# A change to a kernel

A Trainium2 kernel in Tile for eight cores. Each change is traced through the code before it is run; then its result is given, and at the end why.

## The inputs

From the reference program:

~~~python
kernel_name = 'mk_sandwich_d1_jaxref_r2_04111c'
~~~

The reference program's inputs, by name, type and shape, before any split over the cores:

~~~text
L0_attn_x: bfloat16 [4, 2048, 512]
L0_attn_w_in: bfloat16 [512, 1024]
L0_attn_b_in: bfloat16 [1024]
L0_attn_w_gx: bfloat16 [8, 128, 64]
L0_attn_b_gx: bfloat16 [512]
L0_attn_w_ga: bfloat16 [8, 128, 64]
L0_attn_b_ga: bfloat16 [512]
L0_attn_a_real_param: bfloat16 [512]
L0_attn_a_imag_param: bfloat16 [512]
L0_attn_w_out: bfloat16 [1024, 512]
L0_attn_b_out: bfloat16 [512]
L0_ffn_t_emb: bfloat16 [4, 512]
L0_ffn_sw1: bfloat16 [512, 1024]
L0_ffn_sb1: bfloat16 [1024]
L0_ffn_sw3: bfloat16 [512, 1024]
L0_ffn_sb3: bfloat16 [1024]
L0_ffn_sw2: bfloat16 [1024, 512]
L0_ffn_sb2: bfloat16 [512]
L0_ffn_w1: bfloat16 [8, 512, 512]
L0_ffn_b1: bfloat16 [8, 512]
L0_ffn_w2: bfloat16 [8, 512, 512]
L0_ffn_b2: bfloat16 [8, 512]
~~~

## The kernel

This version passes the check below. Lines that stand in the diff are not repeated here, as marked.

~~~python
import math
import concourse.bass as bass
import concourse.tile as tile
from concourse import mybir
from concourse.masks import make_identity
F32 = mybir.dt.float32
BF = mybir.dt.bfloat16
ALU = mybir.AluOpType
AF = mybir.ActivationFunctionType
P = 128
NB = 4
T = 256
G8 = [list(range(8))]
MAGIC = 12582912.0
FLOOR = 1e-6
RES_E = [((3 * r) % 8, (3 * r + 7) % 8) for r in range(8)]
E_RES = [sorted(r for r in range(8) if e in RES_E[r]) for e in range(8)]
def input_shard_spec():
    return {"L0_attn_x": (None, ("core_a", "core_b", "hbm"), None)}
def kernel(tc, ins, outs):
    nc = tc.nc
# ... lines 22 to 27 stand in the diff
        tc.sbuf_pool(name="wk", bufs=1) as wk,
        tc.sbuf_pool(name="wk2", bufs=2) as wk2,
        tc.tile_pool(name="dp", bufs=1, space=bass.MemoryType.DRAM) as dp,
# ... lines 31 to 73 stand in the diff
        nc.sync.dma_start(out=sw3[:], in_=ins["L0_ffn_sw3"].rearrange("(k p) n -> p k n", p=P))
        w1 = []
        for e in range(8):
            t = wp.tile([P, 4, 512], BF, name=f"w1_{e}")
            nc.sync.dma_start(out=t[:], in_=ins["L0_ffn_w1"][e].rearrange("(k p) n -> p k n", p=P))
            w1.append(t)
        b1T = wp.tile([8, 4, P], BF, name="b1T")
        for e in range(2):
            nc.sync.dma_start(out=b1T[e * 4:(e + 1) * 4], in_=ins["L0_ffn_b1"].rearrange("(i e) (m p) -> e m i p", e=2, p=P)[e])
        bD = wp.tile([9, 512], BF, name="bD")
        nc.sync.dma_start(out=bD[0:8, :], in_=ins["L0_ffn_b2"][:, :])
        nc.sync.dma_start(out=bD[8:9, :], in_=ins["L0_ffn_sb2"][:].rearrange("(o n) -> o n", o=1))
        sw2 = wp.tile([P, 8, 512], BF, name="sw2")
        nc.sync.dma_start(out=sw2[:], in_=ins["L0_ffn_sw2"].rearrange("(k p) n -> p k n", p=P))
        w2 = []
        for e in range(8):
# ... lines 90 to 185 stand in the diff
                for q2 in range(2):
                    ps = pm.tile([P, 2, T], F32, name="ps", tag="mm")
                    for j in range(2):
# ... lines 189 to 380 stand in the diff
                inc = cc.remote_dma_broadcast_einops(ev[:], ob[:], remote_sem=recv, repeat="R p h f -> S R p h f")
                cc.wait_inc(recv, inc, acquire=[ev[:]])
# ... lines 383 to 393 stand in the diff
~~~

## The check

Each version is built for the chip and then run in the instruction-level simulator with its race detector on. The run must end, and the outputs must be finite and agree with the reference within bounds. A version can fail by a data race, a semaphore race, a deadlock, NaN or inf, wrong values, a read of memory that it has not written, or a refusal by the build. The simulator fills memory that was never written with NaN and refuses most reads of bytes that still belong to an earlier tile. Tile gives a tile its slot at its first write; tiles of one tag take their slots in the order in which the code first writes them, while other ready work may be reordered; a deadlock over slots is found when the kernel is built.

## Change 1, to the kernel above

~~~diff
--- before.py
+++ after.py
@@ -22,6 +22,8 @@
     out = outs[0]
     x_d = ins["L0_attn_x"]
     pid = nc.vector.partition_id()
+    V, G, A, PE = nc.vector, nc.gpsimd, nc.scalar, nc.tensor
+    ET = mybir.EngineType
     with (
         tc.sbuf_pool(name="wp", bufs=1) as wp,
         tc.sbuf_pool(name="keep", bufs=1) as kp,
@@ -31,43 +33,43 @@
         tc.psum_pool(name="pt", bufs=1) as pt,
         tc.psum_pool(name="pm", bufs=4) as pm,
         tc.psum_pool(name="py", bufs=3) as py,
+        tc.manual_schedule(engines={ET.PE, ET.Activation, ET.DVE, ET.Pool}),
     ):
-        xa = []
-        xr = []
-        for b in range(NB):
+        xa = {}
+        def load_x(b):
             t = wk.tile([P, 2, 512], BF, name="xa", bufs=2)
-            nc.sync.dma_start(out=t[:], in_=x_d[b].rearrange("(h p) c -> p h c", p=P))
-            xa.append(t)
+            for h in range(2):
+                nc.sync.dma_start(out=t[:, h], in_=x_d[b, h * P:(h + 1) * P, :])
+            xa[b] = t
+        load_x(0)
+        w_in = wp.tile([P, 4, 1024], BF, name="w_in")
+        for k in range(4):
+            nc.sync.dma_start(out=w_in[:, k], in_=ins["L0_attn_w_in"][k * P:(k + 1) * P, :])
         prow = wp.tile([40, P], BF, name="prow")
         o = 0
         poff = {}
-        for nm, n in (("b_in", 8), ("b_gx", 4), ("b_ga", 4), ("a_real_param", 4), ("a_imag_param", 4)):
-            nc.sync.dma_start(out=prow[o:o + n, :], in_=ins["L0_attn_" + nm][:].rearrange("(m p) -> m p", p=P))
+        for nm, n in (("attn_b_in", 8), ("attn_b_gx", 4), ("attn_b_ga", 4), ("attn_a_real_param", 4),
+                      ("attn_a_imag_param", 4), ("ffn_sb1", 8), ("ffn_sb3", 8)):
+            nc.scalar.dma_start(out=prow[o:o + n, :], in_=ins["L0_" + nm][:].rearrange("(m p) -> m p", p=P))
             poff[nm] = o
             o += n
-        for nm in ("sb1", "sb3"):
-            nc.sync.dma_start(out=prow[o:o + 8, :], in_=ins["L0_ffn_" + nm][:].rearrange("(m p) -> m p", p=P))
-            poff[nm] = o
-            o += 8
-        w_in = wp.tile([P, 4, 1024], BF, name="w_in")
-        for k in range(4):
-            nc.sync.dma_start(out=w_in[:, k], in_=ins["L0_attn_w_in"][k * P:(k + 1) * P, :])
         w_g = []
         for nm in ("w_gx", "w_ga"):
             t = wp.tile([P, 8, 64], BF, name=nm)
             nc.sync.dma_start(out=t[:], in_=ins["L0_attn_" + nm].rearrange("n i o -> i n o"))
             w_g.append(t)
+        load_x(1)
         w_out = wp.tile([P, 8, 512], BF, name="w_out")
         nc.sync.dma_start(out=w_out[:], in_=ins["L0_attn_w_out"].rearrange("(k p) n -> p k n", p=P))
         b_out = wp.tile([1, 512], BF, name="b_out")
         nc.sync.dma_start(out=b_out[:], in_=ins["L0_attn_b_out"][:].rearrange("(o n) -> o n", o=1))
-        for b in range(NB):
+        xr = {}
+        def load_xr(b):
             t = kp.tile([P, 2, 512], BF, name=f"xr{b}")
             for h in range(2):
-                for q in range(4):
-                    nc.sync.dma_start(out=t[q * 32:(q + 1) * 32, h],
-                                      in_=x_d[b].rearrange("(k r) c -> r k c", r=8)[h * 4 + q])
-            xr.append(t)
+                nc.sync.dma_start(out=t[:, h], in_=x_d[b].rearrange("(k r) c -> r k c", r=8)[h * 4:(h + 1) * 4])
+            xr[b] = t
+        load_xr(0)
         sw1 = wp.tile([P, 4, 1024], BF, name="sw1")
         nc.sync.dma_start(out=sw1[:], in_=ins["L0_ffn_sw1"].rearrange("(k p) n -> p k n", p=P))
         sw3 = wp.tile([P, 4, 1024], BF, name="sw3")
@@ -90,96 +92,110 @@
             t = wp.tile([P, 4, 512], BF, name=f"w2_{e}")
             nc.sync.dma_start(out=t[:], in_=ins["L0_ffn_w2"][e].rearrange("(k p) n -> p k n", p=P))
             w2.append(t)
+        for b in range(1, NB):
+            load_xr(b)
+        A.preload_act_table_set("natural_log_exp_and_others")
         ident = wp.tile([P, P], BF, name="ident")
         make_identity(nc, ident[:])
+        mhalf = wp.tile([P, 8], F32, name="mhalf")
+        G.memset(mhalf[:], -0.5)
         ones = wp.tile([P, T], F32, name="ones")
-        nc.gpsimd.memset(ones[:], 1.0)
+        G.memset(ones[:], 1.0)
         ones_b = wp.tile([1, P], BF, name="ones_b")
-        nc.gpsimd.memset(ones_b[:], 1.0)
-        mhalf = wp.tile([P, 8], F32, name="mhalf")
-        nc.gpsimd.memset(mhalf[:], -0.5)
+        G.memset(ones_b[:], 1.0)
         cst = wp.tile([P, 4], F32, name="cst")
-        nc.gpsimd.memset(cst[:, 0:1], FLOOR)
-        nc.gpsimd.memset(cst[:, 1:2], math.log(0.5))
-        nc.gpsimd.memset(cst[:, 2:3], math.pi / 2)
-        sel = wp.tile([8, 8, 64], BF, name="sel")
-        nc.vector.tensor_copy(out=sel[:], in_=ident[0:8, 0:8].unsqueeze(2).to_broadcast([8, 8, 64]))
-        selD = wp.tile([9, 8, 32], BF, name="selD")
-        nc.gpsimd.memset(selD[:], 2.0)
-        for r in range(8):
-            e1, e2 = RES_E[r]
-            nc.vector.tensor_tensor(out=selD[0:8, r, :], in0=ident[0:8, e1:e1 + 1].to_broadcast([8, 32]),
-                                    in1=ident[0:8, e2:e2 + 1].to_broadcast([8, 32]), op=ALU.add)
-        nc.gpsimd.tensor_scalar(out=sw2[:], in0=sw2[:], scalar1=2.0, scalar2=None, op0=ALU.mult)
-        pp = pt.tile([P, 40], BF, name="pp", tag="tp")
-        nc.tensor.transpose(pp[:], prow[:], ident[0:40, 0:40])
-        par = wp.tile([P, 40], F32, name="par")
-        nc.vector.tensor_copy(out=par[:], in_=pp[:])
-        b_in = par[:, poff["b_in"]:poff["b_in"] + 8]
-        sb1 = par[:, poff["sb1"]:poff["sb1"] + 8]
-        sb3 = par[:, poff["sb3"]:poff["sb3"] + 8]
-        hb = wp.tile([P, 8], F32, name="hb")
-        nc.vector.tensor_scalar(out=hb[:], in0=par[:, poff["b_gx"]:poff["b_gx"] + 8], scalar1=0.5, scalar2=None, op0=ALU.mult)
-        ar = par[:, poff["a_real_param"]:poff["a_real_param"] + 4]
-        ai = par[:, poff["a_imag_param"]:poff["a_imag_param"] + 4]
-        sp = wp.tile([P, 4], F32, name="sp")
-        k1 = wp.tile([P, 4], F32, name="k1")
-        k2 = wp.tile([P, 4], F32, name="k2")
-        nc.scalar.activation(sp[:], ar, AF.Abs)
-        nc.scalar.activation(sp[:], sp[:], AF.Exp, scale=-1.0)
-        nc.scalar.activation(sp[:], sp[:], AF.Ln, bias=1.0)
-        nc.vector.scalar_tensor_tensor(out=sp[:], in0=ar, scalar=0.0, in1=sp[:], op0=ALU.max, op1=ALU.add)
-        nc.vector.tensor_scalar(out=k1[:], in0=sp[:], scalar1=-4.0, scalar2=None, op0=ALU.mult)
-        nc.vector.tensor_scalar(out=k2[:], in0=ai, scalar1=1.0 / (4 * math.pi), scalar2=None, op0=ALU.mult)
+        G.memset(cst[:, 0:1], FLOOR)
+        G.memset(cst[:, 1:2], math.log(0.5))
+        G.memset(cst[:, 2:3], math.pi / 2)
         mtab = wp.tile([P, 16], F32, name="mtab")
-        nc.gpsimd.memset(mtab[:, 0:8], 1.0)
-        nc.gpsimd.memset(mtab[:, 8:16], 0.0)
-        mask = wp.tile([P, 8], F32, name="mask")
-        nc.vector.tensor_copy(out=mask[:], in_=mtab[:, bass.ds(8 - pid, 8)])
-        rmask = wp.tile([P, 4, 8], F32, name="rmask")
-        nc.gpsimd.memset(rmask[:], 1.0)
-        nc.gpsimd.memset(rmask[:, :, 0:1], 0.0)
+        G.memset(mtab[:, 0:8], 1.0)
+        G.memset(mtab[:, 8:16], 0.0)
         def ln_stats(src2, name, eps):
             n = len(src2)
             mv = wk2.tile([P, n, 2], F32, name="mv_" + name)
             for i, s in enumerate(src2):
                 st = wk2.tile([P, 6], F32, name="st_" + name)
-                nc.vector.bn_stats(out=st[:], in_=s)
-                nc.vector.bn_aggr(out=mv[:, i], in_=st[:])
+                V.bn_stats(out=st[:], in_=s)
+                V.bn_aggr(out=mv[:, i], in_=st[:])
             rs = wk2.tile([P, n], F32, name="rs_" + name)
-            nc.gpsimd.tensor_scalar(out=rs[:], in0=mv[:, :, 1], scalar1=eps, scalar2=None, op0=ALU.add)
-            nc.gpsimd.tensor_tensor(out=rs[:], in0=rs[:], in1=mhalf[:, 0:n], op=ALU.pow)
+            G.tensor_scalar(out=rs[:], in0=mv[:, :, 1], scalar1=eps, scalar2=None, op0=ALU.add)
+            G.tensor_tensor(out=rs[:], in0=rs[:], in1=mhalf[:, 0:n], op=ALU.pow)
             return mv, rs
-        def transpose_in(xn, name):
+        def transpose_in(xn, name, bufs=1):
             tp = pt.tile([P, 4, T], BF, name="tp", tag="tp")
             for h in range(2):
                 for q in range(4):
-                    nc.tensor.transpose(tp[:, q, h * P:(h + 1) * P], xn[:, h, q * P:(q + 1) * P], ident[:])
-            xT = wk.tile([P, 4, T], BF, name=name)
-            nc.scalar.copy(out=xT[:], in_=tp[:])
+                    PE.transpose(tp[:, q, h * P:(h + 1) * P], xn[:, h, q * P:(q + 1) * P], ident[:])
+            xT = wk.tile([P, 4, T], BF, name=name, bufs=bufs)
+            A.copy(out=xT[:], in_=tp[:])
             return xT
-        st_all = {}
-        pays = {}
-        def stage_a(b):
+        S = [dict() for _ in range(NB)]
+        def s1(b):
             mv, rs = ln_stats([xa[b][:, h] for h in range(2)], "a", 1e-5)
             xn = wk2.tile([P, 2, 512], BF, name="xn")
             for h in range(2):
-                nc.vector.tensor_scalar(out=xn[:, h], in0=xa[b][:, h], scalar1=mv[:, h, 0:1], scalar2=rs[:, h:h + 1],
-                                        op0=ALU.subtract, op1=ALU.mult)
-            xT = transpose_in(xn, "xT")
-            xh = wk.tile([P, 8, T], BF, name="xh")
-            for m2 in range(4):
+                V.tensor_scalar(out=xn[:, h], in0=xa[b][:, h], scalar1=mv[:, h, 0:1], scalar2=rs[:, h:h + 1],
+                                op0=ALU.subtract, op1=ALU.mult)
+            S[b]["xn"] = xn
+            if b + 2 < NB:
+                load_x(b + 2)
+        s1(0)
+        pp = pt.tile([P, 40], BF, name="pp", tag="tp")
+        PE.transpose(pp[:], prow[:], ident[0:40, 0:40])
+        par = wp.tile([P, 40], F32, name="par")
+        V.tensor_copy(out=par[:], in_=pp[:])
+        b_in = par[:, poff["attn_b_in"]:poff["attn_b_in"] + 8]
+        sb1 = par[:, poff["ffn_sb1"]:poff["ffn_sb1"] + 8]
+        sb3 = par[:, poff["ffn_sb3"]:poff["ffn_sb3"] + 8]
+        hb = wp.tile([P, 8], F32, name="hb")
+        V.tensor_scalar(out=hb[:], in0=par[:, poff["attn_b_gx"]:poff["attn_b_gx"] + 8], scalar1=0.5, scalar2=None, op0=ALU.mult)
+        ar = par[:, poff["attn_a_real_param"]:poff["attn_a_real_param"] + 4]
+        ai = par[:, poff["attn_a_imag_param"]:poff["attn_a_imag_param"] + 4]
+        def consts():
+            sp = wp.tile([P, 4], F32, name="sp")
+            A.activation(sp[:], ar, AF.Abs)
+            A.activation(sp[:], sp[:], AF.Exp, scale=-1.0)
+            A.activation(sp[:], sp[:], AF.Ln, bias=1.0)
+            V.scalar_tensor_tensor(out=sp[:], in0=ar, scalar=0.0, in1=sp[:], op0=ALU.max, op1=ALU.add)
+            V.tensor_scalar(out=k1[:], in0=sp[:], scalar1=-4.0, scalar2=None, op0=ALU.mult)
+            V.tensor_scalar(out=k2[:], in0=ai, scalar1=1.0 / (4 * math.pi), scalar2=None, op0=ALU.mult)
+        k1 = wp.tile([P, 4], F32, name="k1")
+        k2 = wp.tile([P, 4], F32, name="k2")
+        mask = wp.tile([P, 8], F32, name="mask")
+        nmask = wp.tile([P, 8], F32, name="nmask")
+        sel = wp.tile([8, 8, 64], BF, name="sel")
+        selD = wp.tile([9, 8, 32], BF, name="selD")
+        def consts2():
+            V.tensor_copy(out=mask[:], in_=mtab[:, bass.ds(8 - pid, 8)])
+            V.tensor_scalar(out=nmask[:], in0=mask[:], scalar1=-1.0, scalar2=1.0, op0=ALU.mult, op1=ALU.add)
+            V.tensor_copy(out=sel[:], in_=ident[0:8, 0:8].unsqueeze(2).to_broadcast([8, 8, 64]))
+            G.memset(selD[:], 2.0)
+            for r in range(8):
+                e1, e2 = RES_E[r]
+                V.tensor_tensor(out=selD[0:8, r, :], in0=ident[0:8, e1:e1 + 1].to_broadcast([8, 32]),
+                                in1=ident[0:8, e2:e2 + 1].to_broadcast([8, 32]), op=ALU.add)
+        def s2(b):
+            S[b]["xT"] = transpose_in(S[b]["xn"], "xT")
+        def s3(b):
+            xT = S[b]["xT"]
+            xh = wk.tile([P, 2, 4, T], BF, name="xh")
+            xhf = xh[:].rearrange("p a q t -> p (a q) t")
+            for m2 in (0, 1, 2, 3):
                 ps = pm.tile([P, 2, T], F32, name="ps", tag="mm")
                 for j in range(2):
                     m = m2 * 2 + j
                     for k in range(4):
-                        nc.tensor.matmul(ps[:, j], w_in[:, k, m * P:(m + 1) * P], xT[:, k], start=(k == 0), stop=(k == 3))
-                for j in range(2):
-                    m = m2 * 2 + j
-                    if j == 0:
-                        nc.scalar.activation(xh[:, m], ps[:, j], AF.Identity, bias=b_in[:, m:m + 1])
-                    else:
-                        nc.vector.tensor_scalar(out=xh[:, m], in0=ps[:, j], scalar1=b_in[:, m:m + 1], scalar2=None, op0=ALU.add)
+                        PE.matmul(ps[:, j], w_in[:, k, m * P:(m + 1) * P], xT[:, k], start=(k == 0), stop=(k == 3))
+                if m2 % 2 == 0:
+                    for j in range(2):
+                        m = m2 * 2 + j
+                        A.activation(xhf[:, m], ps[:, j], AF.Identity, bias=b_in[:, m:m + 1])
+                else:
+                    V.tensor_tensor(out=xhf[:, m2 * 2:m2 * 2 + 2], in0=ps[:],
+                                    in1=b_in[:, m2 * 2:m2 * 2 + 2].unsqueeze(2).to_broadcast([P, 2, T]), op=ALU.add)
+            S[b]["xh"] = xh
+        def s4(b):
+            xhf = S[b]["xh"][:].rearrange("p a q t -> p (a q) t")
             thx = wk.tile([P, 4, T], BF, name="thx")
             tha = wk.tile([P, 4, T], F32, name="tha")
             for g, dst in ((1, tha), (0, thx)):
@@ -189,192 +205,218 @@
                         q = q2 * 2 + j
                         for half in range(2):
                             n = 2 * q + half
-                            nc.tensor.matmul(ps[half * 64:(half + 1) * 64, j], w_g[g][:, n, :], xh[:, n], start=True, stop=True)
+                            PE.matmul(ps[half * 64:(half + 1) * 64, j], w_g[g][:, n, :], xhf[:, n], start=True, stop=True)
                     for j in range(2):
                         q = q2 * 2 + j
-                        nc.scalar.activation(dst[:, q], ps[:, j], AF.Tanh, scale=0.5, bias=hb[:, g * 4 + q:g * 4 + q + 1])
+                        A.activation(dst[:, q], ps[:, j], AF.Tanh, scale=0.5, bias=hb[:, g * 4 + q:g * 4 + q + 1])
+            S[b].update(thx=thx, tha=tha)
+        def parts(b):
+            return [(0, 2), (2, 4)] if b == 0 else [(0, 4)]
+        def e1(b):
+            d = S[b]
+            tha = d["tha"]
             H = wk.tile([P, 4, T], F32, name="H")
+            rho = wk.tile([P, 4, T], F32, name="rho")
+            z = wk.tile([P, 4, T], F32, name="z", tag="zv")
+            u = wk.tile([P, 4, T], F32, name="u", tag="p2")
+            E = V if b == 0 else G
+            A.preload_act_table_set("natural_log_exp_and_others")
+            for lo, hi in parts(b):
+                for q in range(lo, hi):
+                    V.tensor_tensor_scan(out=H[:, q], data0=tha[:, q], data1=ones[:], initial=0.0, op0=ALU.add, op1=ALU.add)
+                    A.activation(rho[:, q], tha[:, q], AF.Exp, scale=k1[:, q:q + 1], bias=k1[:, q:q + 1])
+                A.activation(z[:, lo:hi], rho[:, lo:hi], AF.Square)
+                E.tensor_tensor(out=u[:, lo:hi], in0=H[:, lo:hi], in1=k2[:, lo:hi].unsqueeze(2).to_broadcast([P, hi - lo, T]), op=ALU.mult)
+                V.tensor_scalar(out=z[:, lo:hi], in0=z[:, lo:hi], scalar1=1.0 - FLOOR, scalar2=0.0, op0=ALU.subtract, op1=ALU.min)
+                V.tensor_scalar(out=tha[:, lo:hi], in0=u[:, lo:hi], scalar1=MAGIC, scalar2=MAGIC, op0=ALU.add, op1=ALU.subtract)
+                E.tensor_tensor(out=u[:, lo:hi], in0=u[:, lo:hi], in1=tha[:, lo:hi], op=ALU.subtract)
+            d.update(H=H, rho=rho, z=z, u=u)
+        def e1b(b):
+            d = S[b]
+            z = d["z"]
+            nrm = wk.tile([P, 4, T], BF, name="nrm")
+            Pc = kp.tile([P, 4, T], BF, name="st_Pc", bufs=3)
+            for lo, hi in parts(b):
+                A.activation(z[:, lo:hi], z[:, lo:hi], AF.Ln, scale=-1.0, bias=cst[:, 0:1])
+                A.activation(nrm[:, lo:hi], z[:, lo:hi], AF.Exp, scale=0.5, bias=cst[:, 1:2])
             for q in range(4):
-                nc.vector.tensor_tensor_scan(out=H[:, q], data0=tha[:, q], data1=ones[:], initial=0.0, op0=ALU.add, op1=ALU.add)
-            z = wk.tile([P, 4, T], F32, name="z")
-            nc.vector.scalar_tensor_tensor(out=z[:], in0=tha[:], scalar=1.0, in1=k1[:].unsqueeze(2).to_broadcast([P, 4, T]),
-                                           op0=ALU.add, op1=ALU.mult)
-            rho = wk.tile([P, 4, T], F32, name="rho")
-            nc.scalar.activation(rho[:], z[:], AF.Exp)
-            nc.scalar.activation(z[:], z[:], AF.Exp, scale=2.0)
-            Pc = kp.tile([P, 4, T], BF, name="st_Pc", bufs=2)
-            for q in range(4):
-                nc.scalar.activation(Pc[:, q], H[:, q], AF.Exp, scale=k1[:, q:q + 1])
-            nc.vector.tensor_scalar(out=z[:], in0=z[:], scalar1=1.0 - FLOOR, scalar2=0.0, op0=ALU.subtract, op1=ALU.min)
-            nc.scalar.activation(z[:], z[:], AF.Ln, scale=-1.0, bias=cst[:, 0:1])
-            nrm = wk.tile([P, 4, T], BF, name="nrm")
-            nc.scalar.activation(nrm[:], z[:], AF.Exp, scale=0.5, bias=cst[:, 1:2])
-            w = wk.tile([P, 4, T], BF, name="w")
-            nc.vector.scalar_tensor_tensor(out=w[:], in0=thx[:], scalar=1.0, in1=nrm[:], op0=ALU.add, op1=ALU.mult)
-            u = wk.tile([P, 4, T], F32, name="u")
-            n_ = tha
-            nc.vector.tensor_tensor(out=u[:], in0=H[:], in1=k2[:].unsqueeze(2).to_broadcast([P, 4, T]), op=ALU.mult)
-            nc.vector.tensor_scalar(out=n_[:], in0=u[:], scalar1=MAGIC, scalar2=MAGIC, op0=ALU.add, op1=ALU.subtract)
-            nc.vector.tensor_tensor(out=u[:], in0=u[:], in1=n_[:], op=ALU.subtract)
-            nc.scalar.activation(n_[:], u[:], AF.Abs)
-            s = kp.tile([P, 4, T], BF, name="st_s", bufs=2)
-            c = kp.tile([P, 4, T], BF, name="st_c", bufs=2)
-            nc.scalar.activation(s[:], u[:], AF.Sin, scale=2 * math.pi)
-            nc.scalar.activation(c[:], n_[:], AF.Sin, scale=-2 * math.pi, bias=cst[:, 2:3])
-            cw = wk.tile([P, 4, T], BF, name="cw")
-            sw = w
-            nc.vector.tensor_tensor(out=cw[:], in0=c[:], in1=w[:], op=ALU.mult)
-            nc.vector.tensor_tensor(out=sw[:], in0=s[:], in1=w[:], op=ALU.mult)
-            t1 = nrm
-            t2 = thx
-            vr = wk.tile([P, 4, T], BF, name="vr")
-            vi = wk.tile([P, 4, T], BF, name="vi")
-            nc.vector.tensor_tensor(out=vr[:], in0=xh[:, 0:4], in1=cw[:], op=ALU.mult)
-            nc.gpsimd.tensor_tensor(out=t1[:], in0=xh[:, 4:8], in1=sw[:], op=ALU.mult)
-            nc.vector.tensor_tensor(out=vi[:], in0=xh[:, 4:8], in1=cw[:], op=ALU.mult)
-            nc.gpsimd.tensor_tensor(out=t2[:], in0=xh[:, 0:4], in1=sw[:], op=ALU.mult)
-            nc.vector.tensor_tensor(out=vr[:], in0=vr[:], in1=t1[:], op=ALU.add)
-            nc.vector.tensor_tensor(out=vi[:], in0=vi[:], in1=t2[:], op=ALU.subtract)
-            gr = kp.tile([P, 4, T], BF, name="st_gr", bufs=2)
-            gi = kp.tile([P, 4, T], BF, name="st_gi", bufs=2)
-            for q in range(4):
-                nc.vector.tensor_tensor_scan(out=gr[:, q], data0=rho[:, q], data1=vr[:, q], initial=0.0, op0=ALU.mult, op1=ALU.add)
-                nc.vector.tensor_tensor_scan(out=gi[:, q], data0=rho[:, q], data1=vi[:, q], initial=0.0, op0=ALU.mult, op1=ALU.add)
-            pay = kp.tile([P, 3, 4], F32, name="pay", bufs=2)
-            pays[b] = pay
-            nc.gpsimd.tensor_copy(out=pay[:, 0], in_=H[:, :, T - 1])
-            nc.gpsimd.tensor_copy(out=pay[:, 1], in_=gr[:, :, T - 1])
-            nc.gpsimd.tensor_copy(out=pay[:, 2], in_=gi[:, :, T - 1])
-            st_all[b] = (Pc, s, c, gr, gi)
-        V = nc.vector
-        hins = {}
-        def carry(b):
-            car = kp.tile([P, 8, 3, 4], F32, name="car", bufs=2)
+                A.activation(Pc[:, q], d["H"][:, q], AF.Exp, scale=k1[:, q:q + 1])
+            d.update(nrm=nrm, Pc=Pc)
+        def e2(b):
+            d = S[b]
+            u, n_ = d["u"], d["tha"]
+            cs = kp.tile([P, 2, 4, T], BF, name="st_cs", bufs=3)
+            A.preload_act_table_set("silu_and_others")
+            for lo, hi in parts(b):
+                A.activation(n_[:, lo:hi], u[:, lo:hi], AF.Abs)
+                A.activation(cs[:, 1, lo:hi], u[:, lo:hi], AF.Sin, scale=2 * math.pi)
+                A.activation(cs[:, 0, lo:hi], n_[:, lo:hi], AF.Sin, scale=-2 * math.pi, bias=cst[:, 2:3])
+            d["cs"] = cs
+        def v1_(b):
+            d = S[b]
+            thx, nrm, cs, xh = d["thx"], d["nrm"], d["cs"], d["xh"]
+            w = nrm
+            csw = wk.tile([P, 2, 4, T], BF, name="csw", tag="csw")
+            vv = wk.tile([P, 2, 4, T], BF, name="vv", tag="zv")
+            p2 = wk.tile([P, 2, 4, T], BF, name="p2")
+            E = V if b == 0 else G
+            for lo, hi in parts(b):
+                n = hi - lo
+                V.scalar_tensor_tensor(out=w[:, lo:hi], in0=thx[:, lo:hi], scalar=1.0, in1=nrm[:, lo:hi], op0=ALU.add, op1=ALU.mult)
+                wb = w[:, lo:hi].unsqueeze(1).to_broadcast([P, 2, n, T])
+                V.tensor_tensor(out=csw[:, :, lo:hi], in0=cs[:, :, lo:hi], in1=wb, op=ALU.mult)
+                E.tensor_tensor(out=p2[:, :, lo:hi], in0=xh[:, :, lo:hi], in1=csw[:, 1:2, lo:hi].to_broadcast([P, 2, n, T]), op=ALU.mult)
+                V.tensor_tensor(out=vv[:, :, lo:hi], in0=xh[:, :, lo:hi], in1=csw[:, 0:1, lo:hi].to_broadcast([P, 2, n, T]), op=ALU.mult)
+            d.update(vv=vv, p2=p2)
+        def v2_(b):
+            d = S[b]
+            vv, p2, rho = d["vv"], d["p2"], d["rho"]
+            gg = kp.tile([P, 2, 4, T], BF, name="st_gg", bufs=3)
+            for lo, hi in parts(b):
+                V.tensor_tensor(out=vv[:, 0, lo:hi], in0=vv[:, 0, lo:hi], in1=p2[:, 1, lo:hi], op=ALU.add)
+                V.tensor_tensor(out=vv[:, 1, lo:hi], in0=vv[:, 1, lo:hi], in1=p2[:, 0, lo:hi], op=ALU.subtract)
+                for q in range(lo, hi):
+                    for a in range(2):
+                        V.tensor_tensor_scan(out=gg[:, a, q], data0=rho[:, q], data1=vv[:, a, q], initial=0.0, op0=ALU.mult, op1=ALU.add)
+            d["gg"] = gg
+        def send(b):
+            d = S[b]
+            cs, gg, Pc = d["cs"], d["gg"], d["Pc"]
+            pay = kp.tile([P, 4, 4], F32, name="pay", bufs=2)
+            t = kp.tile([P, 4, 4], F32, name="payt", bufs=2)
+            L = T - 1
+            V.tensor_tensor(out=pay[:, 0:2], in0=cs[:, :, :, L], in1=Pc[:, :, L].unsqueeze(1).to_broadcast([P, 2, 4]), op=ALU.mult)
+            V.tensor_tensor(out=t[:, 0:2], in0=gg[:, :, :, L], in1=cs[:, 0:1, :, L].to_broadcast([P, 2, 4]), op=ALU.mult)
+            V.tensor_tensor(out=t[:, 2:4], in0=gg[:, :, :, L], in1=cs[:, 1:2, :, L].to_broadcast([P, 2, 4]), op=ALU.mult)
+            V.tensor_tensor(out=pay[:, 2], in0=t[:, 0], in1=t[:, 3], op=ALU.subtract)
+            V.tensor_tensor(out=pay[:, 3], in0=t[:, 1], in1=t[:, 2], op=ALU.add)
+            car = kp.tile([P, 8, 4, 4], F32, name="car", bufs=2)
             with tc.collective(replica_groups=G8, shared_outs=[car[:]], sems=1) as cc:
                 (recv,) = cc.sems
-                inc = cc.remote_dma_broadcast_einops(car[:], pays[b][:], remote_sem=recv, repeat="R p a q -> S p R a q")
+                inc = cc.remote_dma_broadcast_einops(car[:], pay[:], remote_sem=recv, repeat="R p a q -> S p R a q")
                 cc.wait_inc(recv, inc, acquire=[car[:]])
-            NQ = 4
-            carv = car[:].rearrange("p R a q -> p a q R")
-            def tl(nm):
-                return kp.tile([P, NQ, 8], F32, name=nm, bufs=2)
-            mH, cum, S_, A_, U_, N_, E_, SN, CS = [tl(n) for n in ("mH", "cum", "S_", "A_", "U_", "N_", "E_", "SN", "CS")]
-            maskb = mask[:].unsqueeze(1).to_broadcast([P, NQ, 8])
-            k1bb = k1[:].unsqueeze(2).to_broadcast([P, NQ, 8])
-            k2bb = k2[:].unsqueeze(2).to_broadcast([P, NQ, 8])
-            V = nc.vector
-            V.tensor_tensor(out=mH[:], in0=carv[:, 0], in1=maskb, op=ALU.mult)
-            V.tensor_tensor_scan(out=cum[:].rearrange("p a b -> p (a b)"), data0=rmask[:].rearrange("p a b -> p (a b)"),
-                                 data1=mH[:].rearrange("p a b -> p (a b)"), initial=0.0, op0=ALU.mult, op1=ALU.add)
-            V.tensor_tensor(out=S_[:], in0=cum[:, :, 7:8].to_broadcast([P, NQ, 8]), in1=cum[:], op=ALU.subtract)
-            V.tensor_tensor(out=A_[:], in0=S_[:], in1=k1bb, op=ALU.mult)
-            nc.scalar.activation(E_[:], A_[:], AF.Exp)
-            V.tensor_tensor(out=U_[:], in0=S_[:], in1=mH[:], op=ALU.add)
-            V.tensor_tensor(out=U_[:], in0=U_[:], in1=k2bb, op=ALU.mult)
-            V.tensor_scalar(out=N_[:], in0=U_[:], scalar1=MAGIC, scalar2=MAGIC, op0=ALU.add, op1=ALU.subtract)
-            V.tensor_tensor(out=U_[:], in0=U_[:], in1=N_[:], op=ALU.subtract)
-            nc.scalar.activation(N_[:], U_[:], AF.Abs)
-            nc.scalar.activation(SN[:], U_[:], AF.Sin, scale=2 * math.pi)
-            nc.scalar.activation(CS[:], N_[:], AF.Sin, scale=-2 * math.pi, bias=cst[:, 2:3])
-            V.tensor_tensor(out=E_[:], in0=E_[:], in1=maskb, op=ALU.mult)
-            V.tensor_tensor(out=CS[:], in0=CS[:], in1=E_[:], op=ALU.mult)
-            V.tensor_tensor(out=SN[:], in0=SN[:], in1=E_[:], op=ALU.mult)
-            V.tensor_tensor(out=A_[:], in0=CS[:], in1=carv[:, 1], op=ALU.mult)
-            V.tensor_tensor(out=U_[:], in0=SN[:], in1=carv[:, 2], op=ALU.mult)
-            V.tensor_tensor(out=A_[:], in0=A_[:], in1=U_[:], op=ALU.subtract)
-            V.tensor_tensor(out=N_[:], in0=CS[:], in1=carv[:, 2], op=ALU.mult)
-            V.tensor_tensor(out=U_[:], in0=SN[:], in1=carv[:, 1], op=ALU.mult)
-            V.tensor_tensor(out=N_[:], in0=N_[:], in1=U_[:], op=ALU.add)
-            hin = kp.tile([P, 2, NQ], F32, name="hin", bufs=2)
-            V.tensor_reduce(out=hin[:, 0], in_=A_[:], axis=mybir.AxisListType.X, op=ALU.add)
-            V.tensor_reduce(out=hin[:, 1], in_=N_[:], axis=mybir.AxisListType.X, op=ALU.add)
-            hins[b] = hin
-        x1s = {}
-        def stage_a2(b):
-            Pc, s, c, gr, gi = st_all[b]
-            hin = hins[b]
+            d["car"] = car
+        def comb(b):
+            d = S[b]
+            car = d["car"]
+            V.tensor_tensor(out=car[:].rearrange("p R a q -> p R (a q)"), in0=car[:].rearrange("p R a q -> p R (a q)"),
+                            in1=mask[:].unsqueeze(2).to_broadcast([P, 8, 16]), op=ALU.mult)
+            V.tensor_tensor(out=car[:, :, 0], in0=car[:, :, 0], in1=nmask[:].unsqueeze(2).to_broadcast([P, 8, 4]), op=ALU.add)
+            cur = car
+            n = 8
+            while n > 1:
+                n //= 2
+                X = kp.tile([P, n, 4, 4], F32, name=f"cX{n}")
+                Y = kp.tile([P, n, 4, 4], F32, name=f"cY{n}")
+                cv = cur[:].rearrange("p (n two) a q -> p n two a q", two=2)
+                for i in range(2):
+                    for dst, kind in ((X, 0), (Y, 1)) if i == 0 else ():
+                        V.tensor_tensor(out=dst[:], in0=cv[:, :, 0], in1=cv[:, :, 1, kind:kind + 1].to_broadcast([P, n, 4, 4]), op=ALU.mult)
+                V.tensor_tensor(out=X[:, :, 0::2], in0=X[:, :, 0::2], in1=Y[:, :, 1::2], op=ALU.subtract)
+                V.tensor_tensor(out=X[:, :, 1::2], in0=X[:, :, 1::2], in1=Y[:, :, 0::2], op=ALU.add)
+                V.tensor_tensor(out=X[:, :, 2:4], in0=X[:, :, 2:4], in1=cv[:, :, 1, 2:4], op=ALU.add)
+                cur = X
+            d["hin"] = cur
+        def corr(b):
+            d = S[b]
+            Pc, gg, cs, hin = d["Pc"], d["gg"], d["cs"], d["hin"]
             for q in range(4):
-                nc.vector.scalar_tensor_tensor(out=gr[:, q], in0=Pc[:, q], scalar=hin[:, 0, q:q + 1], in1=gr[:, q], op0=ALU.mult, op1=ALU.add)
-                nc.vector.scalar_tensor_tensor(out=gi[:, q], in0=Pc[:, q], scalar=hin[:, 1, q:q + 1], in1=gi[:, q], op0=ALU.mult, op1=ALU.add)
-            h = wk.tile([P, 8, T], BF, name="h")
-            t1 = wk.tile([P, 4, T], BF, name="vr")
-            t2 = wk.tile([P, 4, T], BF, name="vi")
-            nc.gpsimd.tensor_tensor(out=t1[:], in0=s[:], in1=gi[:], op=ALU.mult)
-            nc.gpsimd.tensor_tensor(out=t2[:], in0=s[:], in1=gr[:], op=ALU.mult)
-            nc.vector.tensor_tensor(out=h[:, 0:4], in0=c[:], in1=gr[:], op=ALU.mult)
-            nc.vector.tensor_tensor(out=h[:, 4:8], in0=c[:], in1=gi[:], op=ALU.mult)
-            nc.vector.tensor_tensor(out=h[:, 0:4], in0=h[:, 0:4], in1=t1[:], op=ALU.subtract)
-            nc.vector.tensor_tensor(out=h[:, 4:8], in0=h[:, 4:8], in1=t2[:], op=ALU.add)
-            hv = h[:].rearrange("p k (t r) -> p k r t", r=8)
+                for a in range(2):
+                    V.scalar_tensor_tensor(out=gg[:, a, q], in0=Pc[:, q], scalar=hin[:, 0, 2 + a, q:q + 1], in1=gg[:, a, q],
+                                           op0=ALU.mult, op1=ALU.add)
+            h = wk.tile([P, 2, 4, T], BF, name="h", tag="csw")
+            sg = wk.tile([P, 2, 4, T], BF, name="p2")
+            E = V if b == 0 else G
+            E.tensor_tensor(out=sg[:], in0=gg[:], in1=cs[:, 1:2].to_broadcast([P, 2, 4, T]), op=ALU.mult)
+            V.tensor_tensor(out=h[:], in0=gg[:], in1=cs[:, 0:1].to_broadcast([P, 2, 4, T]), op=ALU.mult)
+            V.tensor_tensor(out=h[:, 0], in0=h[:, 0], in1=sg[:, 1], op=ALU.subtract)
+            V.tensor_tensor(out=h[:, 1], in0=h[:, 1], in1=sg[:, 0], op=ALU.add)
+            d["h"] = h
+        def wout(b):
+            hv = S[b]["h"][:].rearrange("p a q (t r) -> p (a q) r t", r=8)
             ys = []
             for hh in range(2):
                 y = py.tile([P, 512], F32, name="y", tag="y")
-                nc.tensor.matmul(y[:], ones_b[:], b_out[:], start=True, stop=False, skip_group_check=True)
+                PE.matmul(y[:], ones_b[:], b_out[:], start=True, stop=False, skip_group_check=True)
                 for k in range(8):
                     for q in range(4):
-                        nc.tensor.matmul(y[q * 32:(q + 1) * 32, :], hv[:, k, hh * 4 + q, :], w_out[:, k], start=False,
-                                         stop=(k == 7), skip_group_check=True, tile_position=(0, q * 32))
+                        PE.matmul(y[q * 32:(q + 1) * 32, :], hv[:, k, hh * 4 + q, :], w_out[:, k], start=False,
+                                  stop=(k == 7), skip_group_check=True, tile_position=(0, q * 32))
                 ys.append(y)
-            mv, rs = ln_stats([y[:] for y in ys], "y", 1e-5)
+            S[b]["ys"] = ys
+        def apply(mv, rs, src):
             nmr = wk2.tile([P, 2], F32, name="nmr")
-            nc.vector.scalar_tensor_tensor(out=nmr[:], in0=mv[:, :, 0], scalar=-1.0, in1=rs[:], op0=ALU.mult, op1=ALU.mult)
-            x1 = xr[b]
+            V.scalar_tensor_tensor(out=nmr[:], in0=mv[:, :, 0], scalar=-1.0, in1=rs[:], op0=ALU.mult, op1=ALU.mult)
             xn = wk2.tile([P, 2, 512], BF, name="xn")
             for hh in range(2):
-                nc.scalar.activation(xn[:, hh], ys[hh][:], AF.Identity, scale=rs[:, hh:hh + 1], bias=nmr[:, hh:hh + 1])
-            nc.vector.tensor_tensor(out=x1[:], in0=x1[:], in1=xn[:], op=ALU.add)
+                A.activation(xn[:, hh], src[hh][:], AF.Identity, scale=rs[:, hh:hh + 1], bias=nmr[:, hh:hh + 1])
+            return xn
+        def lny(b):
+            ys = S[b]["ys"]
+            mv, rs = ln_stats([y[:] for y in ys], "y", 1e-5)
+            xn = apply(mv, rs, ys)
+            x1 = xr[b]
+            V.tensor_tensor(out=x1[:], in0=x1[:], in1=xn[:], op=ALU.add)
             mv, rs = ln_stats([x1[:, hh] for hh in range(2)], "f", 1e-5)
             xn = wk2.tile([P, 2, 512], BF, name="xn")
             for hh in range(2):
-                nc.vector.tensor_scalar(out=xn[:, hh], in0=x1[:, hh], scalar1=mv[:, hh, 0:1], scalar2=rs[:, hh:hh + 1],
-                                        op0=ALU.subtract, op1=ALU.mult)
-            return transpose_in(xn, "xfT")
-        def stage_b(b, xfT):
-            hs = wk.tile([P, 8, T], BF, name="hs")
-            for m in range(8):
+                V.tensor_scalar(out=xn[:, hh], in0=x1[:, hh], scalar1=mv[:, hh, 0:1], scalar2=rs[:, hh:hh + 1],
+                                op0=ALU.subtract, op1=ALU.mult)
+            S[b]["xf"] = xn
+        def xft(b):
+            S[b]["xfT"] = transpose_in(S[b]["xf"], "xfT")
+        def up_s(b, ms):
+            xfT = S[b]["xfT"]
+            if 0 in ms:
+                S[b]["hs"] = wk.tile([P, 8, T], BF, name="hs")
+            hs = S[b]["hs"]
+            for m in ms:
                 ps = pm.tile([P, 2, T], F32, name="ps", tag="mm")
                 for j, wt in ((0, sw1), (1, sw3)):
                     for k in range(4):
-                        nc.tensor.matmul(ps[:, j], wt[:, k, m * P:(m + 1) * P], xfT[:, k], start=(k == 0), stop=(k == 3))
+                        PE.matmul(ps[:, j], wt[:, k, m * P:(m + 1) * P], xfT[:, k], start=(k == 0), stop=(k == 3))
                 sl = wk2.tile([P, T], BF, name="sl")
-                nc.scalar.activation(sl[:], ps[:, 0], AF.Silu, bias=sb1[:, m:m + 1])
-                nc.vector.scalar_tensor_tensor(out=hs[:, m], in0=ps[:, 1], scalar=sb3[:, m:m + 1], in1=sl[:], op0=ALU.add, op1=ALU.mult)
-            xv = xfT[:].rearrange("p k (r t) -> p k r t", r=8)
+                A.activation(sl[:], ps[:, 0], AF.Silu, bias=sb1[:, m:m + 1])
+                V.scalar_tensor_tensor(out=hs[:, m], in0=ps[:, 1], scalar=sb3[:, m:m + 1], in1=sl[:], op0=ALU.add, op1=ALU.mult)
+        def up_m(b):
+            xv = S[b]["xfT"][:].rearrange("p k (r t) -> p k r t", r=8)
             hm = wk.tile([P, 4, 2, 4, 2, 32], BF, name="hm")
             for i in range(4):
                 ps = pm.tile([P, 2, 4, 64], F32, name="ps", tag="mm")
-                nc.tensor.matmul(ps[:], b1T[:, i], sel[:], start=True, stop=False)
+                PE.matmul(ps[:], b1T[:, i], sel[:], start=True, stop=False)
                 for j in range(2):
                     e = 2 * i + j
                     lo, hi = E_RES[e]
                     for m in range(4):
                         for k in range(4):
-                            nc.tensor.matmul(ps[:, j, m], w1[e][:, k, m * P:(m + 1) * P], xv[:, k, lo:hi + 1:hi - lo, :],
-                                             start=False, stop=(j == 1 and m == 3 and k == 3))
-                nc.scalar.activation(hm[:, i], ps[:], AF.Gelu)
+                            PE.matmul(ps[:, j, m], w1[e][:, k, m * P:(m + 1) * P], xv[:, k, lo:hi + 1:hi - lo, :],
+                                      start=False, stop=(j == 1 and m == 3 and k == 3))
+                A.activation(hm[:, i], ps[:], AF.Gelu)
+            S[b]["hm"] = hm
+        def down(b):
+            hs, hm = S[b]["hs"], S[b]["hm"]
             zs = []
             for hh in range(2):
                 z = py.tile([P, 512], F32, name="z", tag="y")
-                nc.tensor.matmul(z[:], selD[:, hh * 4:(hh + 1) * 4, :], bD[:], start=True, stop=False, skip_group_check=True)
+                PE.matmul(z[:], selD[:, hh * 4:(hh + 1) * 4, :], bD[:], start=True, stop=False, skip_group_check=True)
                 for m in range(8):
-                    nc.tensor.matmul(z[:], hs[:, m, hh * P:(hh + 1) * P], sw2[:, m], start=False, stop=False, skip_group_check=True)
+                    PE.matmul(z[:], hs[:, m, hh * P:(hh + 1) * P], sw2[:, m], start=False, stop=False, skip_group_check=True)
                 for sl_ in range(2):
                     for k in range(4):
                         for q in range(4):
                             r = hh * 4 + q
                             e = RES_E[r][sl_]
                             idx = E_RES[e].index(r)
-                            nc.tensor.matmul(z[q * 32:(q + 1) * 32, :], hm[:, e // 2, e % 2, k, idx, :], w2[e][:, k],
-                                             start=False, stop=(sl_ == 1 and k == 3), skip_group_check=True,
-                                             tile_position=(0, q * 32))
+                            PE.matmul(z[q * 32:(q + 1) * 32, :], hm[:, e // 2, e % 2, k, idx, :], w2[e][:, k],
+                                      start=False, stop=(sl_ == 1 and k == 3), skip_group_check=True,
+                                      tile_position=(0, q * 32))
                 zs.append(z)
+            S[b]["zs"] = zs
+        def lnz(b):
+            zs = S[b]["zs"]
             mv, rs = ln_stats([z[:] for z in zs], "z", 16e-5)
-            nmr = wk2.tile([P, 2], F32, name="nmr")
-            nc.vector.scalar_tensor_tensor(out=nmr[:], in0=mv[:, :, 0], scalar=-1.0, in1=rs[:], op0=ALU.mult, op1=ALU.mult)
-            ob = wk2.tile([P, 2, 512], BF, name="xn")
-            for hh in range(2):
-                nc.scalar.activation(ob[:, hh], zs[hh][:], AF.Identity, scale=rs[:, hh:hh + 1], bias=nmr[:, hh:hh + 1])
-            nc.vector.tensor_tensor(out=ob[:], in0=ob[:], in1=xr[b][:], op=ALU.add)
+            ob = apply(mv, rs, zs)
+            V.tensor_tensor(out=ob[:], in0=ob[:], in1=xr[b][:], op=ALU.add)
             ev = dp.tile([8, P, 2, 512], BF, name=f"ev{b}")
             with tc.collective(replica_groups=G8, shared_outs=[ev[:]], sems=1) as cc:
                 (recv,) = cc.sems
@@ -383,11 +425,67 @@
             for R in range(8):
                 nc.sync.dma_start(out=out[b, R * T:(R + 1) * T, :].rearrange("(k h q) c -> q k h c", k=32, h=2),
                                   in_=ev[R].rearrange("(q k) h c -> q k h c", q=4))
-        stage_a(0)
-        carry(0)
+        s2(0)
+        consts()
+        s3(0)
+        A.preload_act_table_set("silu_and_others")
+        s4(0)
+        s1(1)
+        e1(0)
+        consts2()
+        s2(1)
+        e1b(0)
+        e2(0)
+        v1_(0)
+        s3(1)
+        v2_(0)
+        s4(1)
+        send(0)
+        e1(1)
+        s1(2)
+        e1b(1)
+        e2(1)
+        v1_(1)
+        v2_(1)
+        send(1)
+        comb(0)
+        corr(0)
+        wout(0)
+        s2(2)
+        s3(2)
+        lny(0)
+        s4(2)
+        V.tensor_scalar(out=sw2[:], in0=sw2[:], scalar1=2.0, scalar2=None, op0=ALU.mult)
+        xft(0)
         for b in range(NB):
+            n = b + 2
+            up_s(b, range(0, 4))
             if b + 1 < NB:
-                stage_a(b + 1)
-                carry(b + 1)
-            xfT = stage_a2(b)
-            stage_b(b, xfT)
+                comb(b + 1)
+                corr(b + 1)
+            up_s(b, range(4, 8))
+            if n < NB:
+                e1(n)
+                e1b(n)
+            up_m(b)
+            if b + 1 < NB:
+                wout(b + 1)
+            if n < NB:
+                e2(n)
+            down(b)
+            if n < NB:
+                v1_(n)
+            if b + 1 < NB:
+                lny(b + 1)
+            if n < NB:
+                v2_(n)
+                send(n)
+            lnz(b)
+            if n + 1 < NB:
+                s1(n + 1)
+                s2(n + 1)
+            if b + 1 < NB:
+                xft(b + 1)
+            if n + 1 < NB:
+                s3(n + 1)
+                s4(n + 1)
~~~

### Trace

1. Hunks in order.
- Names `V, G, A, PE, ET`, and `tc.manual_schedule` over PE, Activation, DVE and Pool.
- Loads: `xa` in two halves, at most two live; `prow` issued from `nc.scalar`; `xr` in one DMA per half.
- Constants: `nmask` added, `rmask` gone; `sel`, `selD`, `mask` move into `consts2`.
- `stage_a` becomes s1..s4, e1, e1b, e2, v1_, v2_. Shared tags in `wk`: "zv" (z, vv), "p2" (u, p2, sg), "csw" (csw, h).
- `carry` becomes send/comb with a payload [P,4,4]. `stage_a2` and `stage_b` become corr, wout, lny, xft, up_s, up_m, down, lnz.
- The main sequence interleaves batches two deep.

2. Parameter rows: 8+4+4+4+4+8+8 = 40, the height of `prow`. `hb` reads eight columns from `attn_b_gx`, covering gx and ga. `k1`, `k2`, `mask`, `nmask`, `sel`, `selD` are created before the calls and written in `consts()`/`consts2()`. First reads: `k1` in e1(0) after `consts()`, `sel` in up_m(0), `mask` in `consts2()` itself, right after its write. `mhalf` is written before s1(0). All precede.

3. `load_xr`: destination `t[:, h]` is [128,512]; source is `rearrange("(k r) c -> r k c", r=8)[h * 4:(h + 1) * 4]`, [4,32,512]. Both hold 65536 elements, and source order q, k lands on partition q*32+k, exactly what the four old DMAs did. Ranks differ (2-D against 3-D). Whether the builder accepts equal counts with unequal ranks is not settled by the printed lines, and the Trainium skill does not say. A residual risk of a refusal, not a finding.

4. SBUF, bytes per partition.
- wp: w_in 8192, prow 256, w_g 2048, w_out 8192, b_out 1024, sw1+sw3 16384, w1 32768, b1T 1024, bD 1024, sw2 8192, w2 32768, which is 111872. Ident to nmask add 2016, sel 1024, selD 512: 115424.
- keep: xr 8192, Pc 6144, cs 12288, gg 12288, pay and payt 256, car 1024, cX/cY 896: 41088.
- wk: ten of 4096 (xa pair, xh, tha, H, rho, zv, p2, csw, hs, hm) and four of 2048 (xT, thx, nrm, xfT): 49152.
- wk2: xn 4096, sl 1024, small ones at 32 bytes 832: 5952.
- Total 211616 against about 208 KiB, 212992 (the Trainium skill's SBUF page). About 1.3 KiB stays free, a narrow fit. PSUM: 1+4+3 = 8 banks.

5. Do the shared tags ever need a slot whose last reader comes later in an engine's order?
- "zv": z(0) ends in e1b(0), then vv(0) in v1_(0); vv(0) ends in v2_(0), before e1(1). For batch 2: vv(1) ends in v2_(1), z(2) starts in e1(2).
- "p2": u(1) ends in e2(1), p2(1) ends in v2_(1), sg(0) lives in corr(0), sg(1) in corr(1), then u(2) in e1(2).
- "csw": csw(1) ends in v1_(1); h(0) ends in wout(0); h(1) starts in corr(1) and ends in wout(1); csw(2) starts in v1_(2), after it. At b=1, h(2) ends in wout(2) before v1_(3).
- xh(1) starts in s3(1), after v1_(0); tha(3) starts in s4(3), after e2(2). Every handover runs forward in code.

6. Tag "y", three slots. At b=0 wout(1) writes two y tiles and down(0) needs two z tiles before lny(1) reads the y tiles. z0 takes the third slot, and the first matmul of z1 on PE stalls until lny(1) frees a y. lny(1) uses DVE, ACT and Pool only. What stands before it there is v1_(2), e2(2) and up_m's Gelu, none needing down(0). The stall ends. b=1 and b=2 repeat it; b=3 has no wout.

7. Tag "xn", two slots. Allocation order: s1(0), s1(1), s1(2), lny(0) twice, lny(1) twice (#6, #7), lnz(0) (#8), s1(3) (#9). #7 is `S[1]["xf"]`, read only by xft(1), which stands after `s2(n + 1)`. PE order is s2(3), then xft(1), and s2(3) reads #9. If #9 had to take #7's slot, DVE and PE would wait on each other for ever. Is it bound to that slot? Allocation is from a free pool, so #9 may take the slot of #8 once ob(0) has been sent by the collective. That collective stands earlier in code and needs nothing from s1(3). So the schedule closes, at the price of a wait on the send; under strict rotation it would deadlock. Later iterations issue no s1, and xft(2) frees its tile before lny(3).

8. Tag "tp", one slot: each transpose group is copied out by `A.copy` before the next group. In "mm" each ps has its consumer directly after it. Car slots: car(2) follows comb(0), car(3) follows comb(2) and takes car(1)'s slot, read by comb(1) earlier. Pc, cs and gg have three slots; batch 3 reuses batch 0's, last read in corr(0).

9. Carry algebra. `pay` holds c*Pc, s*Pc, gr*c - gi*s, gi*c + gr*s: multiplier and end state, both rotated. mask[j] = 1 for j < pid; a masked rank becomes (0,0,0,0), then a=0 gains 1: identity. Pair step: X = first*re, Y = first*im; X[0::2] -= Y[1::2], X[1::2] += Y[0::2], then X[2:4] += later's offset. That gives M0*M1 and M1*B0 + B1, over 8, 4, 2 and 1. `hin[:, 0, 2 + a, q:q+1]` is the incoming state, and corr forms e^{iθ}(g + Pc*hin). Rank 0 gets zero. The bfloat16 Pc in the multiplier costs some accuracy, smooth and small.

10. Elementwise part. rho = exp(k1*tha + k1); z = rho², then ln(1 - rho²), as before. tha is overwritten by the rounding only after scan and Exp read it, a tracked dependency. vv[0] = xr*cw + xi*sw and vv[1] = xi*cw - xr*sw use p2[1] and p2[0]: right. The b=0 split into (0,2) and (2,4) covers all q.

11. Engine rules. Pool operands (u, H, k2, xh, csw, gg, cs, mv among them) are all SBUF, so the PSUM page's ban on Pool is kept. `V.tensor_tensor` in s3 has one PSUM input and b_in in SBUF. All two-input DVE operands start at partition 0. sw2 is doubled on V before down(0). Whether "silu_and_others" names a valid set is not shown.

12. Weighing: no certain fault appears. The riskiest new access is the xn write of s1(3) ahead of xft(1), closed by the ob tile that the `remote_dma_broadcast_einops` of lnz(0) releases. Next come the rank mismatch in `load_xr` and the 1.3 KiB margin. The forecast is a pass, with a slot deadlock or a build refusal as the likelier failures.

Verdict before the run: it passes the check (chance of passing: 70 in 100).

### Result

The version passed the check.

## Why change 1 passed

A near version was refused by the build:

~~~text
ValueError: Not enough space for pool "wk2" with 5.8125 kb per partition, max_allocated=0 in MemoryType.SB. There was 3 kb per partition left
Pool allocated at kernel.py:37
~~~

From that version to this one:

~~~diff
--- before.py
+++ after.py
@@ -219,5 +219,5 @@
             rho = wk.tile([P, 4, T], F32, name="rho")
             z = wk.tile([P, 4, T], F32, name="z", tag="zv")
-            u = wk.tile([P, 4, T], F32, name="u")
+            u = wk.tile([P, 4, T], F32, name="u", tag="p2")
             E = V if b == 0 else G
             A.preload_act_table_set("natural_log_exp_and_others")
~~~

The version is close to the SBUF limit, and `u = wk.tile([P, 4, T], F32, name="u", tag="p2")` keeps it inside. A tile of shape [P, 4, 256] in F32 takes 4096 bytes per partition, and `p2` of [P, 2, 4, T] in BF takes 4096 as well, so the shared slot does not grow. Tiles with one tag share slots.

In the near version `name="u"` alone gives `u` its own tag and 4096 bytes more. Its message says `wk2` needs 5.8125 kb while 3 kb are left. With those 4 KiB back, about 7 KiB are left and about 1.2 KiB remain after `wk2`; the message prints the 3 kb without decimals, so it may be rounded. The need is fixed by the code's shapes, the shortage by the message.

The sharing is also safe in order. `u` is last read by the Sin and Abs in `e2`, and `p2` of that batch is first written in `v1_`, after it. `sg` takes the slot in `corr`: `corr(1)` stands before `e1(2)`, and `corr(2)` before `e1(3)`. Each new tile therefore waits only on readers that stand earlier in the code.

On a chip. No chip run of this version is shown, and a pass in the simulator leaves that open.

The trace in hindsight. Steps 4 and 5 decided it: the sum with `u` under "p2", and the order of that slot's users. Step 4's "About 1.3 KiB stays free", repeated in step 12, is confirmed only roughly: its sum leaves 1376 bytes, while 3 + 4 - 5.8125 KiB, with the 3 taken as exact, gives 1216. The 160 bytes of difference have no printed source and may be no more than rounding of the printed 3 kb. Its 5952 bytes for `wk2` are exactly 5.8125 KiB.

The pass settles that the build takes the unequal ranks in `load_xr` (step 3), the set name "silu_and_others" (step 11) and the slots of "xn" and "y" (steps 6 and 7). The set name rested on no printed line. Step 8 is inexact where it says that `A.copy` copies out each group of tag "tp": `pp` has that tag too and is copied out by `V.tensor_copy`, also before the next group.

To carry over. When a tile is moved onto another tile's one-slot tag to save space, add up the pool bytes with and without the sharing, and check that each user's last read precedes the next user's first write in the code's order, batch by batch.
